# A change to a kernel

A Trainium2 kernel in raw Bass. Each change is traced through the code before it is run; then its result is given, and at the end why.

## The inputs

From the reference program:

~~~python
kernel_name = 'mk_seq_postln_d1_jaxref_r4_c37fb6'
~~~

The reference program's inputs, by name, type and shape:

~~~text
L0_attn_x: float32 [4, 2048, 256]
L0_attn_w_in: float32 [768, 256]
L0_attn_b_in: float32 [768]
L0_attn_w_out: float32 [256, 256]
L0_attn_b_out: float32 [256]
L0_attn_w1: float32 [1024, 256]
L0_attn_b1: float32 [1024]
L0_attn_w2: float32 [256, 1024]
L0_attn_b2: float32 [256]
L0_attn_ln1_g: float32 [256]
L0_attn_ln1_b: float32 [256]
L0_attn_ln2_g: float32 [256]
L0_attn_ln2_b: float32 [256]
L0_ffn_gate_W: float32 [8, 256]
L0_ffn_gate_b: float32 [8]
L0_ffn_wi_W: float32 [1024, 256]
L0_ffn_wi_b: float32 [1024]
L0_ffn_wo_W: float32 [256, 1024]
L0_ffn_wo_b: float32 [256]
L0_ffn_lora_A: float32 [8, 4, 256]
L0_ffn_lora_B: float32 [8, 1024, 4]
~~~

## The kernel

This version passes the check below. Parts that the changes do not touch are left out, as marked.

~~~python
from contextlib import ExitStack
import concourse.bass as bass
from concourse import mybir
F32 = mybir.dt.float32
F32R = mybir.dt.float32r
ALU = mybir.AluOpType
ACT = mybir.ActivationFunctionType
AX = mybir.AxisListType
P = 128
B, T, D = 4, 2048, 256
H, HD = 16, 16
STRIDE = 8
F = 1024
E, R = 8, 4
EPS = 1e-5
NT = T // P
KT = D // P
LAST = B - 1
FT = F // P
NQ = NT // STRIDE
QW = NQ * P
AT = 2
# ... lines 23 to 25 left out
CT = 4
# ... lines 27 to 29 left out
PR = 2 * HD
VW = HD + 1
HROWS = 3 * HD
SROWS = HROWS + 2
HALF = P // 2
UNITS = 2 * NQ
PIECES = T // 512
MPP = NQ * PIECES
# ... lines 38 to 54 stand in the diff
for _b in range(B):
    _beside = ([("F", _b - 1, 3)] if _b else []) + [("M", _b, 1)] + ([("M", _b - 1, 0)] if _b else []) + [("M", _b, 2), ("M", _b, 3)]
# ... lines 57 to 68 left out
def build_steps():
    steps = []
    put = steps.append
    pending = []
    def down(half):
        if len(pending) <= LAG:
            return
        i = pending[0]
        put(("dn", i, half))
        if half == 1:
            pending.pop(0)
            if i % FT == FT - 1:
                put(("sum", i // FT))
# ... lines 82 to 88 left out
    def piece(b, q, part):
# ... lines 90 to 105 left out
        else:
# ... lines 107 to 112 left out
            if q and q + XB - 1 < NA:
                put(("ldx", b, CHUNKS[q + XB - 1]))
    def pieces(b):
# ... lines 116 to 132 stand in the diff
    mine = [0]
    def mx(b):
        m = mine[0]
        if m < PAIRS * MPP:
            put(("mx", b, m // MPP, m % MPP))
            mine[0] += 1
            if m % MPP == MPP - 1:
                put(("ng", b, m // MPP))
# ... lines 141 to 161 stand in the diff
                extra.setdefault(j, []).extend(s)
# ... lines 163 to 219 stand in the diff
        def scores(s):
            put(("sc", b, s // KK, s % KK))
# ... lines 222 to 224 left out
        def weighted(s):
            if s >= 0:
                put(("at", b, s // KK, s % KK))
                if s % KK == KK - 1:
                    put(("or", b, s // KK))
# ... lines 230 to 243 stand in the diff
                put(("kld", b, p + 2))
# ... lines 245 to 254 left out
        def step(s):
            scores(s)
            maxima(s)
# ... lines 258 to 294 stand in the diff
        first, middle, third, last = blocks_of("tail", b)
        def items(k, extra, ended):
# ... lines 297 to 317 stand in the diff
            put(("dn", i, 0))
# ... lines 319 to 336 left out
        mine[0] = 0
# ... lines 338 to 344 left out
for _s in STEPS:
    _kinds[_s[0]] = _kinds.get(_s[0], 0) + 1
    assert _s not in COUNT, _s
    COUNT[_s] = _kinds[_s[0]]
def N(*step):
    return COUNT[step]
# ... lines 351 to 354 left out
for _s in STEPS:
    if _s[0] in ("l2a", "la"):
        LN[_s] = len(LN)
        LN_STEPS.append(_s)
NORMED, FINAL = {}, {}
# ... lines 360 to 371 stand in the diff
for _s in STEPS:
# ... lines 373 to 377 left out
    _banks = []
    if _w == "wt":
        _banks = [bank_of(_s[1])]
    elif _w in ALONE:
        _banks = [UP if _beside else OUT]
    elif _w == "pt":
        _banks = [IN]
    elif _w in ("pk", "pq"):
        _banks = [KQ]
# ... lines 387 to 393 stand in the diff
        _banks = [OUT]
    elif _w == "up" and _s[2] == 0:
        _banks = [UP]
    elif _w == "dn" and _s[1] % FT == 0:
        _banks = [DOWN + _s[2]]
    if _banks:
        BANK[_s] = _banks[0]
# ... lines 401 to 409 left out
for _s in STEPS:
# ... lines 411 to 424 left out
for _s in STEPS:
# ... lines 426 to 435 left out
for _s in STEPS:
    if _s[0] == "kld":
        _k = _s[2] % SLOTS
# ... lines 439 to 450 stand in the diff
    return g
# ... lines 452 to 461 stand in the diff
    with ctx:
        top = [nc.sbuf_base]
        def place(name, shape, dt, at=None):
# ... lines 465 to 468 left out
            if at is None:
                at = -(-top[0] // 32) * 32
# ... lines 471 to 479 left out
        wup_at = -(-top[0] // 32) * 32
# ... lines 481 to 483 left out
        ga = keep("ga", [P, KT, GW], F32R)
# ... lines 485 to 487 left out
        crow = keep("crow", [P, D])
# ... lines 489 to 492 left out
        cols = keep("cols", [P, 64])
# ... lines 494 to 503 left out
        mx = keep("mx", [P, 2, PIECES, UNITS])
# ... lines 505 to 508 left out
        turned_at = -(-top[0] // 32) * 32
        turned = [[keep(f"turned{i}{s}", [P, KT, CW], F32R) for s in "hl"] for i in range(2)]
        hid_at = -(-top[0] // 32) * 32
        hid = [[keep(f"hid{i}{s}", [P, CW], F32R) for s in "hl"] for i in range(RING)]
        rows_at = -(-top[0] // 32) * 32
# ... lines 514 to 516 left out
        us = keep("us", [P, CT, UROWS])
        gcopy = keep("gcopy", [P, CT, GW])
        uall = keep("uall", [P, CT, E + ER])
        pickm = keep("pickm", [P, CT])
        picke = keep("picke", [P, CT, E])
# ... lines 522 to 528 left out
        SLOT = 9216
        kslot = [place(f"kslot{i}", [P, T], F32R, r0 + SLOT * i)[0] for i in range(SLOTS)]
        qslot = [place(f"qslot{i}", [P, QW], F32R, r0 + SLOT * i + 8192)[0] for i in range(SLOTS)]
# ... lines 532 to 546 left out
        def stage(at, limit, *items):
            tiles = []
            for name, shape in items:
                t, at = place(name, shape, F32, at)
                tiles.append(t)
            assert at <= limit, (items, at, limit)
            return tiles
# ... lines 554 to 565 stand in the diff
        y_d = nc.dram_tensor("y_d", [B, P, NQ, STRIDE, D], F32, kind="Internal").ap()
# ... lines 567 to 569 left out
        G1, G2, BIN, B1C, BINS, B1S, QB = 0, 2, 4, 10, 18, 24, 32
        wload = [sem(f"wload{i}") for i in range(13)]
        vturn = sem("vturn")
        p_const, p_ident = sem("p_const"), sem("p_ident")
        d_setup, a_setup, pe_setup = sem("d_setup"), sem("a_setup"), sem("pe_setup")
# ... lines 575 to 591 left out
        vare_done, rstd_done, norm_done, final_done = sem("vare_done"), sem("rstd_done"), sem("norm_done"), sem("final_done")
# ... lines 593 to 597 left out
        maxmm_done, maxr_done, negm_done, negs_done = (
            sem("maxmm_done"), sem("maxr_done"), sem("negm_done"), sem("negs_done"))
# ... lines 600 to 608 left out
        up_done, act_done, hi_done, lo_done = sem("up_done"), sem("act_done"), sem("hi_done"), sem("lo_done")
        half_done, down_done, sum_done = sem("half_done"), sem("down_done"), sem("sum_done")
        gate_done, gatec_done, pick_done = sem("gate_done"), sem("gatec_done"), sem("pick_done")
        pickt_done, ust_done = sem("pickt_done"), sem("ust_done")
# ... lines 613 to 622 left out
        def _(sp):
# ... lines 624 to 647 left out
            def step(what, *a):
# ... lines 649 to 769 left out
                elif what == "fb":
                    h = a[0]
                    _, bb, n = BLOCKS[-1]
                    sp.wait_ge(fnorm_done, AT * (h + 1))
                    sp.dma_start(o_v[bb, :, h, 2 * n:2 * n + 2, :], rows[ROW_OF[len(BLOCKS) - 1]][:, 2 * h:2 * h + 2, :]).then_inc(fst, 16)
                elif what == "st":
                    w, bb, n = BLOCKS[a[0]]
# ... lines 777 to 783 stand in the diff
            for s in STEPS:
# ... lines 785 to 789 left out
        def _(pool):
# ... lines 791 to 793 left out
            for e in range(E):
                nc.gpsimd.memset(rank[:, e:e + 1], float(E - e)).then_inc(p_const, 1)
            pool.wait_ge(p_ident, 1)
            nc.gpsimd.affine_select(out=ident[:], in_=ident[:], compare_op=ALU.not_equal, fill=1.0, base=0,
                                    pattern=[[-1, P]], channel_multiplier=1).then_inc(p_ident, 1)
# ... lines 799 to 807 stand in the diff
                    nc.gpsimd.tensor_tensor(arstd[:, i, :], avare[:, i, :], mhalf[:, 0:AT], ALU.pow).then_inc(arstd_done, 1)
                elif what == "xc":
# ... lines 810 to 812 left out
                    if n > 4:
                        k, v = X1_STORE[(b, c)]
                        pool.wait_ge(x1st[k], v - 16)
# ... lines 816 to 821 stand in the diff
                    pool.wait_ge(anorm_done, AT * N("pb", b, c))
                    pool.wait_ge(xc_done, n)
                    if n == 1:
                        pool.wait_ge(wload[11], 16)
                    nc.gpsimd.tensor_tensor(x_c[:], x_c[:], brow[:, None, :].to_broadcast([P, AT, D]), ALU.add).then_inc(xb_done, 1)
# ... lines 827 to 846 left out
                elif what == "opj":
# ... lines 848 to 851 left out
                    nc.gpsimd.tensor_tensor(xg[:], xg[:], x1, ALU.add).then_inc(xsg_done, 1)
                elif what in ("l2a", "la"):
# ... lines 854 to 864 stand in the diff
                    h = a[0]
                    pool.wait_ge(fvare_done, h + 1)
                    nc.gpsimd.tensor_tensor(arstd[:, h, :], avare[:, h, :], mhalf[:, 0:AT], ALU.pow).then_inc(frstd_done, 1)
# ... lines 868 to 880 left out
        def _(act):
            def group(k):
                    what, i = SG[k]
                    at = bank_of(k)
                    act.wait_ge(pe_setup, k + 1)
# ... lines 886 to 892 stand in the diff
                        nc.scalar.activation(wa[0][:, i, 0:512], bank, ACT.Copy, scale=cols[:, G1 + i:G1 + i + 1]
                                             ).then_inc(a_setup, 1)
                    elif what == "vo":
                        nc.scalar.activation(wa[0][:, i, 512:1024], bank, ACT.Copy, scale=cols[:, G1 + i:G1 + i + 1]
                                             ).then_inc(a_setup, 1)
                    elif what in ("upM", "upF"):
                        kt, half = i // 2, i % 2
                        s = cols[:, G2 + kt:G2 + kt + 1] if what == "upM" else 1.0
                        nc.scalar.activation(wup[what[2]][0][:, kt, 512 * half:512 * half + 512], bank, ACT.Copy,
                                             scale=s).then_inc(a_setup, 1)
                    elif what in ("dnM", "dnF"):
                        nc.scalar.activation(wdn[what[2]][0][:, 2 * i:2 * i + 2, :].rearrange("p k d -> p (k d)"), bank,
                                             ACT.Copy).then_inc(a_setup, 1)
                    elif what == "ga":
                        act.wait_ge(p_const, 2 + E)
                        nc.scalar.activation(ga[:, :, 0:E + ER], ps[:, at, 0:2 * (E + ER)].rearrange(
                            "p (k n) -> p k n", k=KT), ACT.Copy).then_inc(a_setup, 1)
                    elif what == "bst":
# ... lines 911 to 919 stand in the diff
                    setup()
                elif what == "wt":
# ... lines 922 to 1023 left out
        def _(dve):
            chain = [0]
            def link(ins, hold=True):
                chain[0] += 1
                ins.then_inc(d_setup, 1)
                if hold:
                    dve.wait_ge(d_setup, chain[0])
            def setup():
# ... lines 1032 to 1036 left out
                dve.wait_ge(wload[0], 16)
                dve.wait_ge(wload[2], 32)
                for m in range(6):
# ... lines 1040 to 1062 stand in the diff
                def third(i):
                    return lbs[:, :, ER * i:ER * i + ER].rearrange("p m (e r) -> p m e r", r=R)
# ... lines 1065 to 1069 left out
            def group(k):
                what, i = SG[k]
                if what == "bst":
                    return
                dve.wait_ge(pe_setup, k + 1)
                dve.wait_ge(a_setup, casts(k))
                bank = ps[:, bank_of(k), :]
                if what == "crow":
                    link(nc.vector.tensor_tensor(crow[:], bank[:, 0:D], boutr[:], ALU.add), False)
                elif what == "wout":
                    link(nc.vector.tensor_tensor(wo[1][:].rearrange("p k d -> p (k d)"), bank,
                                                 wo[0][:].rearrange("p k d -> p (k d)"), ALU.subtract), False)
                elif what in ("qk", "vo"):
                    o = 0 if what == "qk" else 512
                    link(nc.vector.scalar_tensor_tensor(out=wa[1][:, i, o:o + 512], in0=bank, scalar=cols[:, G1 + i:G1 + i + 1],
                                                        in1=wa[0][:, i, o:o + 512], op0=ALU.mult, op1=ALU.subtract), False)
                elif what == "upM":
                    kt, o = i // 2, 512 * (i % 2)
                    link(nc.vector.scalar_tensor_tensor(out=wup["M"][1][:, kt, o:o + 512], in0=bank,
                                                        scalar=cols[:, G2 + kt:G2 + kt + 1], in1=wup["M"][0][:, kt, o:o + 512],
                                                        op0=ALU.mult, op1=ALU.subtract), False)
                elif what == "upF":
                    kt, o = i // 2, 512 * (i % 2)
                    link(nc.vector.tensor_tensor(wup["F"][1][:, kt, o:o + 512], bank, wup["F"][0][:, kt, o:o + 512],
                                                 ALU.subtract), False)
                elif what in ("dnM", "dnF"):
                    w = wdn[what[2]]
                    link(nc.vector.tensor_tensor(w[1][:, 2 * i:2 * i + 2, :].rearrange("p k d -> p (k d)"), bank,
                                                 w[0][:, 2 * i:2 * i + 2, :].rearrange("p k d -> p (k d)"), ALU.subtract), False)
                elif what == "ga":
                    link(nc.vector.tensor_tensor(
                        ga[:, :, E + ER:GW], bank[:, 0:GW].rearrange("p (k n) -> p k n", k=KT),
                        ga[:, :, 0:E + ER], ALU.subtract), False)
                    lora()
                assert chain[0] == lows(k), (k, chain[0], lows(k))
            def ln_a(k, y):
                j = k % 2
                for i in range(CT):
                    nc.vector.bn_stats(stats[:, j, i, :], y[:, i, :]).then_inc(stat_done, 1)
                dve.wait_ge(stat_done, CT * (k + 1))
# ... lines 1110 to 1116 stand in the diff
                    nc.vector.bn_aggr(mv[:, j, i, :], stats[:, j, i, :]).then_inc(aggr_done, 1)
                dve.wait_ge(aggr_done, CT * (k + 1))
                if k >= 2:
                    dve.wait_ge(rstd_done, k - 1)
                nc.vector.tensor_scalar(vare[:, j, :], mv[:, j, :, 1], EPS, None, ALU.add).then_inc(vare_done, 1)
            def ln_b(k, y):
                j = k % 2
                dve.wait_ge(rstd_done, k + 1)
                for i in range(CT):
                    nc.vector.tensor_scalar(y[:, i, :], y[:, i, :], mv[:, j, i, 0:1], rstd[:, j, i:i + 1],
                                            ALU.subtract, ALU.mult).then_inc(norm_done, 1)
            def pick(k, part):
                g = N("ga", k)
                if part == 0:
# ... lines 1131 to 1169 stand in the diff
                    i = (n - 1) % 2
# ... lines 1171 to 1216 left out
                elif what == "mx":
                    p, j = a[1:]
                    n = N("mx", *a)
                    g = N("ng", b, p)
                    dve.wait_ge(maxmm_done, n)
# ... lines 1222 to 1228 stand in the diff
                    dve.wait_ge(maxr_done, MPP * g)
# ... lines 1230 to 1236 left out
                    best = negm[:].rearrange("p (e t) -> p e t", e=2)
# ... lines 1238 to 1288 left out
                elif what == "tn":
                    k, part = a
# ... lines 1291 to 1293 left out
                elif what == "sum":
# ... lines 1295 to 1301 left out
                    for h in range(2):
                        dve.wait_ge(half_done if h == 0 else down_done, FT * (k + 1))
                        part = flat(y[:, 2 * h:2 * h + 2, :])
                        nc.vector.tensor_tensor(part, part, ps[:, DOWN + h, :], ALU.add).then_inc(sum_done, 1)
# ... lines 1306 to 1312 stand in the diff
                elif what == "fa":
# ... lines 1314 to 1328 left out
                elif what == "fb":
# ... lines 1330 to 1332 left out
                    for t in range(AT):
                        at = AT * h + t
# ... lines 1335 to 1339 left out
        def _(pe):
            mm = nc.tensor.matmul
            def three(o, l, r, start, stop):
                mm(o, l[0], r[0], start=start, stop=False, skip_group_check=True)
                mm(o, l[0], r[1], start=False, stop=False, skip_group_check=True)
# ... lines 1345 to 1351 stand in the diff
                        return nc.tensor.transpose(o[0:n, col:col + rows], src, ident[0:rows, 0:rows])
                    if what == "wout":
                        pe.wait_ge(wload[1], 16)
# ... lines 1355 to 1357 left out
                    elif what == "qk":
                        pe.wait_ge(wload[0], 16)
# ... lines 1360 to 1366 stand in the diff
                            last = mm(o[:, D:2 * D], nwin[:, 4 + m, P * i:P * i + P], wof[:, m, :], start=m == 0, stop=m == 1)
                    elif what == "crow":
                        pe.wait_ge(d_setup, CVB)
                        for m in range(KT):
                            last = mm(o[:, 0:D], cvb[:, m, :], wof[:, m, :], start=m == 0, stop=m == 1)
                    elif what in ("upM", "upF"):
                        pe.wait_ge(wload[4 if what == "upM" else 6], 16)
                        w = nw1 if what == "upM" else nwi
                        kt, half = i // 2, i % 2
# ... lines 1376 to 1392 left out
            def setup():
# ... lines 1394 to 1403 stand in the diff
                        pe.wait_ge(a_setup, casts(a[0]))
                        pe.wait_ge(d_setup, lows(a[0]))
# ... lines 1406 to 1439 left out
            def step(what, *a):
                b = a[0] if a else None
                if what == "setup":
                    setup()
# ... lines 1444 to 1449 stand in the diff
                if what == "pt":
                    n = N("pt", b, a[1])
                    pe.wait_ge(anorm_done, AT * n)
                    for k in range(KT):
                        for i in range(AT):
                            last = nc.tensor.transpose(ps[:, IN, AW * k + P * i:AW * k + P * i + P], xn[i][:, P * k:P * k + P], ident[:])
                    last.then_inc(ta_done, 1)
# ... lines 1457 to 1462 stand in the diff
                            last = three(ps[:, KQ, AW * m:AW * (m + 1)], [w[:, k, D + P * m:D + P * m + P] for w in wa],
                                         [h[:, k, :] for h in t], m == 0 and k == 0, k == KT - 1)
                    last.then_inc(kmm_done, 1)
# ... lines 1466 to 1471 stand in the diff
                                     [w[:, k, 2 * D:2 * D + n] for w in wa], k == 0, k == KT - 1)
# ... lines 1473 to 1481 left out
                elif what == "mx":
                    p, j = a[1:]
                    piece, t = j // NQ, j % NQ
                    if j == 0:
# ... lines 1486 to 1492 stand in the diff
                    pe.wait_ge(negs_done, 2 * N("ng", *a))
                    nc.tensor.transpose(ps[0:2 * UNITS, bank, 0:P], negs[:].rearrange("p e h t -> p (e h t)"), ident[:]
                                        ).then_inc(mturn_done, 1)
                elif what == "sc":
                    p, kk = a[1:]
                    if kk == 0:
                        pe.wait_ge(mcp, 32 * N("mt", b, p))
                    for i in range(2):
                        at = P * (2 * kk + i)
                        for e in range(2):
                            half = slice(HALF * e, HALF * e + SROWS)
# ... lines 1504 to 1506 left out
                elif what == "at":
                    p, kk = a[1:]
                    n = N("at", *a)
                    pe.wait_ge(exp_done, n)
                    for i in range(2):
                        for e in range(2):
                            v = ((2 * kk + i) * H + 2 * p + e) * VW
                            at = PR * (2 * i + e)
# ... lines 1515 to 1565 left out
                elif what == "pi":
# ... lines 1567 to 1569 left out
                    last.then_inc(pickt_done, 1)
                elif what == "up":
                    i, k = a
# ... lines 1573 to 1580 stand in the diff
                                 k == 0, w == "M" and k == KT - 1)
                    if w == "F" and k == KT - 1:
                        if f == 0:
                            pe.wait_ge(ust_done, N("pi", blk))
# ... lines 1585 to 1587 left out
                elif what == "dn":
                    i, h = a
                    blk, f = i // FT, i % FT
                    pe.wait_ge(lo_done, i + 1)
                    for j in range(2):
                        at = P * (2 * h + j)
# ... lines 1594 to 1616 left out
~~~

## The check

Each version is built for the chip and then run in the instruction-level simulator with its race detector on. The run must end, and the outputs must be finite and agree with the reference within bounds. A version can fail by a data race, a semaphore race, a deadlock, NaN or inf, wrong values, a read of memory that it has not written, or a refusal by the build. The simulator fills memory that was never written with NaN and refuses most reads of bytes that still belong to an earlier tile.

## Change 1, to the kernel above

~~~diff
--- before.py
+++ after.py
@@ -38,17 +38,16 @@
 KK = NT // 2
 STEPS_B = PAIRS * KK
 SLOTS = 3
-EARLY = 2 * MPP
 LEAD = MPP + MPP // 2
+EARLY = LEAD
 ER = E * R
 UROWS = 3 * ER + 2
 GW = 2 * (E + ER)
 LAG = 2
 RING = 3
 ROWS = 3
-PICKA, PICKB = 6, 6
-NPICK = PICKA + PICKB
-FIRST, MEND, GROUPS = 6, 14, 25
+NPICK = 12
+FIRST, BIAS_AT, MEND, GROUPS = 6, 10, 14, 25
 CHUNKS = [2, 3, 4, 5, 6, 7, 0, 1]
 PLACE = {c: q for q, c in enumerate(CHUNKS)}
 BLOCKS, PHASE = [], []
@@ -116,17 +115,20 @@
         return [(b, q, part) for q in range(NA) for part in range(3)]
     def out_chain(b):
         return [[("ot", b, PAIRS - 1)], [("ott", b)], [("opj", b)], [("stg", b)]]
-    def after(k, f):
+    def after(k, f, at):
         if k < 0:
             return
+        what = BLOCKS[k][0]
         if f == 2:
             put(("la", k))
-        elif f == 4:
+        if what == "M" and f == at:
             put(("lb", k))
-        elif f == 5:
+        if what == "F" and f in (3, 4):
+            put(("lf", k, f - 3))
+        if f == (at + 1 if what == "M" else 5):
             put(("st", k))
     def rows_in(k, f, at):
-        if f == 0 and BLOCKS[k][0] == "M":
+        if f == (3 if k == 1 else 0) and BLOCKS[k][0] == "M":
             put(("ld", k))
         if f == at and PHASE[k][0] != "tail" and k + 2 < len(BLOCKS) - 1 and BLOCKS[k + 2][0] == "F":
             put(("ld", k + 2))
@@ -141,21 +143,22 @@
     def projection(b):
         blocks = blocks_of("projection", b)
         todo = pieces(b)
-        extra = {}
-        first = 0
+        extra, weights = {}, {}
         if b == 0:
             k = blocks[0]
-            now = {0: (6, 7), 1: (8, 9), 2: (10,), 3: (11,), 4: (12,), 5: (13,)}
+            now = {0: (5, 6, 7), 1: (8, 9)}
             for j in range(9):
                 piece(*todo.pop(0))
                 for g in now.get(j, ()):
                     put(("wt", g))
-                for s in {5: [("l2a", k)], 6: [("l2b", k)], 7: [("tn", k, 0)], 8: [("tn", k, 1), ("pa", b, CHUNKS[4])]}.get(j, []):
+                for s in {5: [("l2a", k), ("bi", 0)], 6: [("l2b", k), ("bi", 1), ("tn", k, 0)], 7: [("tn", k, 1)],
+                          8: [("pa", b, CHUNKS[4])]}.get(j, []):
                     put(s)
-            for j in range(MEND, GROUPS):
-                extra[j - MEND] = [("wt", j)]
+            weights = {0: (10, 11), 1: (12, 13)}
+            for g in range(MEND, GROUPS):
+                weights[2 + g - MEND] = (g,)
             share = [3, 2, 3, 2, 3, 2]
-            early = LEAD
+            twos = (10, 12, 14, 16, 17, 19)
         else:
             k = blocks[1]
             for j, s in enumerate(out_chain(b - 1)):
@@ -163,57 +166,66 @@
             for j, s in {3: [("l2l", k)], 5: [("l2a", k)], 6: [("l2b", k)]}.items():
                 extra.setdefault(j, []).extend(s)
             share = [2] * 7 + [4] + [2] * 4
-            early = EARLY
+            twos = (16, 17, 24, 25, 32, 33)
         n = FT * len(blocks)
         ended = None
         for j in range(n):
             i = FT * blocks[0] + j
             k, f = i // FT, i % FT
-            ready = k + 1 if k + 1 < len(BLOCKS) else None
+            ready = k + 1
+            usual = BLOCKS[ready][0] if not (b and j < FT) else None
             now = [todo.pop(0) for _ in range(min(share[j] if j < len(share) else 0, len(todo)))]
             put(("up", i, 0))
             put(("up", i, 1))
             pending.append(i)
             if now:
                 piece(*now.pop(0))
+            for g in weights.get(j, ()):
+                put(("wt", g))
+            if usual == "F" and f == 7:
+                put(("pi", ready))
             down(0)
+            if usual == "M" and f == 7:
+                put(("tn", ready, 1))
+            if j == n - 1:
+                put(("sc", b, 0, 0))
+                mx(b)
             down(1)
             put(("ev", i))
             if b and j == 7:
-                put(("tn", k + 1, 0))
+                put(("tn", ready, 0))
             if now:
                 piece(*now.pop(0))
             if b and j == 7:
-                put(("tn", k + 1, 1))
+                put(("tn", ready, 1))
             while now:
                 piece(*now.pop(0))
-            after(k - 1, f)
-            rows_in(k, f, 7)
             for s in extra.get(j, []):
                 put(s)
+            if usual == "M":
+                for s in {0 if j >= FT else 2: [("l2l", ready)], 3: [("l2a", ready)], 4: [("l2b", ready)],
+                          6: [("tn", ready, 0)]}.get(f, []):
+                    put(s)
+            elif usual == "F":
+                for s in {2: [("tn", ready, 0)], 3: [("tn", ready, 1), ("xw", ready)], 4: [("ga", ready)],
+                          5: [("pick", ready, 0), ("pick", ready, 1)], 6: [("pick", ready, 2), ("pick", ready, 3)]}.get(f, []):
+                    put(s)
+            after(k - 1, f, 5)
+            rows_in(k, f, 7)
             if ended is None and not todo:
                 ended = j
             if ended is not None:
                 if j == ended + 1:
                     put(("stx", b, CHUNKS[-1]))
-                if j in (ended + 2, ended + 4, ended + 6):
-                    put(("kld", b, (j - ended) // 2 - 1))
-                d = j - ended - 5
-                if d >= 0 and (mine[0] < early) and (d % 3 != 2 or n - j <= early - mine[0]):
+                if j in (ended + 2, ended + 4, ended + 10):
+                    put(("kld", b, (ended + 2, ended + 4, ended + 10).index(j)))
+                if j in twos:
+                    mx(b)
                     mx(b)
                 if j == n - 4:
                     put(("mt", b, 0))
                     put(("mtd", b, 0))
-            if not (b and j < FT):
-                if BLOCKS[ready][0] == "M":
-                    for s in {0 if j >= FT else 2: [("l2l", ready)], 3: [("l2a", ready)], 5: [("l2b", ready)], 6: [("tn", ready, 0)],
-                              7: [("tn", ready, 1)]}.get(f, []):
-                        put(s)
-                else:
-                    for s in {3: [("tn", ready, 0)], 4: [("tn", ready, 1), ("xw", ready)], 5: [("ga", ready)],
-                              6: [("pick", ready, 0), ("pick", ready, 1)], 7: [("pi", ready)]}.get(f, []):
-                        put(s)
-        assert mine[0] == early, mine
+        assert mine[0] == EARLY + 1, mine
     def attention(b):
         blocks = blocks_of("attention", b)
         n = FT * len(blocks)
@@ -230,14 +242,16 @@
         alone = []
         def turns(s):
             p, kk = s // KK, s % KK
-            if p and kk == (1 if len(blocks) == 2 else 3):
+            if p and kk == 1:
                 alone.append([("ot", b, p - 1)])
             if kk == 4 and p + 1 < PAIRS:
                 alone.insert(0, [("mt", b, p + 1), ("mtd", b, p + 1)])
-        def turned_out(s, hook):
-            if alone and (alone[0][0][0] == "mt" or len(blocks) == 2 or s % KK in (0, 7) or not hook):
+        def turned_out(s, taken):
+            if alone and (alone[0][0][0] == "mt" or len(blocks) == 2 or s % KK in (0, 7) or not taken):
                 for one in alone.pop(0):
                     put(one)
+                return True
+            return taken
         def moves(s):
             p, kk = s // KK, s % KK
             if kk == 1 and p and p + 2 < PAIRS:
@@ -258,37 +272,46 @@
             weighted(s - 1)
             turns(s)
             moves(s)
-        s, hook = 0, []
-        ahead = 2 if len(blocks) == 2 else 0
+        s, hook = 1, []
+        places = [(0, 2, 4, 7)] * 2 if len(blocks) == 2 else [(0, 2, 3, 7), (0, 1, 3, 7), (1, 2, 4, 7)]
         for quarter in range(4 * n):
+            ahead = min(2, quarter // 2) if len(blocks) == 2 else 0
             while s < STEPS_B and s * 4 * n <= (quarter + ahead) * STEPS_B:
                 step(s)
                 s += 1
             i, part = FT * blocks[0] + quarter // 4, quarter % 4
             k, f = i // FT, i % FT
             ready = k + 1
+            at = places[k - blocks[0]]
             if part == 0:
                 put(("up", i, 0))
             elif part == 1:
                 put(("up", i, 1))
                 pending.append(i)
-                after(k - 1, f)
+                after(k - 1, f, 4)
                 rows_in(k, f, 6)
+                if f == at[2] + 1:
+                    put(("pick", ready, 1))
+                if f == at[2] + 2:
+                    put(("pick", ready, 3))
             elif part == 2:
                 down(0)
-                hook = {0: [("tn", ready, 0)], 2: [("tn", ready, 1), ("xw", ready)], 4: [("ga", ready)], 7: [("pi", ready)]}.get(f, [])
+                hook = dict(zip(at, ([("tn", ready, 0)], [("tn", ready, 1), ("xw", ready)], [("ga", ready)], [("pi", ready)]))).get(f, [])
+                taken = bool(hook)
+                if hook and hook[0][0] == "pi" and alone and alone[0][0][0] == "mt":
+                    turned_out(s, False)
                 for one in hook:
                     put(one)
                 if not hook:
-                    turned_out(s, hook)
+                    taken = turned_out(s, False)
             else:
                 put(("ev", i))
-                turned_out(s, hook)
+                turned_out(s, taken)
                 down(1)
-                if f == 4:
+                if f == at[2]:
                     put(("pick", ready, 0))
-                if f == 5:
-                    put(("pick", ready, 1))
+                if f == at[2] + 1:
+                    put(("pick", ready, 2))
         assert s == STEPS_B and not alone
         weighted(STEPS_B - 1)
     def tail(b):
@@ -297,21 +320,29 @@
             for f in range(FT):
                 i = FT * k + f
                 put(("up", i, 0))
-                put(("up", i, 1))
                 pending.append(i)
-                down(0)
-                down(1)
+                if f == 0 and BLOCKS[k][0] == "F" and k != first:
+                    down(0)
+                    put(("pi", k))
+                    put(("up", i, 1))
+                    down(1)
+                else:
+                    put(("up", i, 1))
+                    down(0)
+                    if k == first and f == 7:
+                        put(("tn", k + 1, 1))
+                    down(1)
                 put(("ev", i))
-                after(ended, f)
                 for s in extra.get(f, []):
                     put(s)
+                after(ended, f, 4)
         chain = out_chain(b)
         items(first, {0: [("l2l", middle)] + chain[0], 1: chain[1], 2: chain[2], 3: chain[3], 4: [("l2a", middle)],
-                      5: [("ld", middle), ("l2b", middle)], 6: [("tn", middle, 0)], 7: [("tn", middle, 1)]}, first - 1)
+                      5: [("ld", middle), ("l2b", middle)], 6: [("tn", middle, 0)]}, first - 1)
         items(middle, {0: [("ld", third)], 3: [("tn", third, 0)], 4: [("tn", third, 1), ("xw", third)], 5: [("ga", third)],
-                       6: [("pick", third, 0), ("pick", third, 1)], 7: [("pi", third)]}, first)
-        items(third, {2: [("la", middle)], 4: [("lb", middle)], 5: [("tn", last, 0)], 6: [("tn", last, 1), ("xw", last), ("ga", last)],
-                      7: [("pick", last, 0), ("pick", last, 1), ("pi", last)]}, -1)
+                       6: [("pick", third, 0), ("pick", third, 1)], 7: [("pick", third, 2), ("pick", third, 3)]}, first)
+        items(third, {1: [("la", middle)], 3: [("lb", middle)], 4: [("tn", last, 0)], 5: [("tn", last, 1), ("xw", last)],
+                      6: [("ga", last), ("pick", last, 0), ("pick", last, 1)], 7: [("pick", last, 2), ("pick", last, 3)]}, -1)
         items(last, {}, third)
         while pending:
             i = pending.pop(0)
@@ -360,12 +391,16 @@
 for _s in STEPS:
     if _s[0] == "l2b" or (_s[0] == "lb" and BLOCKS[_s[1]][0] == "M"):
         NORMED[_s] = CT * (len(NORMED) + 1)
-    elif _s[0] == "lb":
-        FINAL[_s] = CT * (len(FINAL) + 1)
+    elif _s[0] == "lf":
+        FINAL[_s[1:]] = AT * (len(FINAL) + 1)
 IN, MX, OUT, UP, DOWN, KQ = 3, 2, 4, 5, 6, 2
 ALONE = ("tn", "ga", "pi", "mt", "ot", "ott", "opj")
 def bank_of(k):
-    return k if k < FIRST else OUT + k % 4 if k < MEND else OUT
+    if k < FIRST:
+        return (2, 0, 1, 3, 4, 5)[k]
+    if k < MEND:
+        return OUT + k % 4 if k < BIAS_AT else DOWN + k % 2
+    return OUT
 BANK, EARLIER = {}, {}
 _latest = {}
 _beside = False
@@ -387,7 +422,8 @@
     elif _w == "pv":
         _banks = [_s[3]]
     elif _w == "mx":
-        _banks = [MX, MX + 1]
+        _at = 0 if _s[2] * MPP + _s[3] < EARLY and _s[3] % 2 else MX
+        _banks = [_at, _at + 1]
     elif _w == "sc":
         _banks = [0, 1]
     elif _w == "at" and _s[3] == 0:
@@ -439,12 +475,10 @@
         KCP[_k] += 96 if _s[2] < SLOTS else 64
         KCP_AT[_s[1:]] = KCP[_k]
 KCP = [_n // B for _n in KCP]
-COLS, CVB = 2, 11
-BIAS_AT = 10
-A_FIRST, A_SETUP = 6, 25
+COLS, BIN_DONE, CVB = 2, 9, 16
+A_SETUP = 25
 def setup_groups():
-    g = [("wout", 0)]
-    g += [("qk", k) for k in range(KT)] + [("vo", k) for k in range(KT)] + [("crow", 0)]
+    g = [("qk", k) for k in range(KT)] + [("wout", 0)] + [("vo", k) for k in range(KT)] + [("crow", 0)]
     g += [("upM", i) for i in range(4)] + [("dnM", i) for i in range(4)]
     g += [("dnF", i) for i in range(4)] + [("upF", i) for i in range(4)]
     g += [("ga", 0), ("bst", 0), ("bst", 1)]
@@ -452,10 +486,13 @@
 SG = setup_groups()
 assert len(SG) == GROUPS
 def casts(k):
-    return k + 2 - (k >= 5)
+    return k + 1 + (2 <= k < 5)
 def lows(k):
-    return CVB + 1 + min(k + 1, GROUPS - 2) + 9 * (k >= BIAS_AT) + 5 * (k >= GROUPS - 3)
-D_FIRST, D_SETUP = lows(FIRST - 1), lows(GROUPS - 1)
+    if k < FIRST:
+        return BIN_DONE + (1, 2, 5, 3, 4, 9)[k]
+    return D_FIRST + min(k, GROUPS - 3) - FIRST + 1 + 9 * (k >= BIAS_AT) + 5 * (k >= GROUPS - 3)
+D_FIRST = lows(FIRST - 1)
+D_SETUP = lows(GROUPS - 1)
 def attention_ffn_kernel(nc, x, w_in, b_in, w_out, b_out, w1, b1, w2, b2, ln1_g, ln1_b, ln2_g, ln2_b,
                          gate_W, gate_b, wi_W, wi_b, wo_W, wo_b, lora_A, lora_B, out):
     ctx = ExitStack()
@@ -554,12 +591,12 @@
         half_at = turned_at + (hid_at - turned_at) // 2
         nwin, nwout = stage(turned_at, half_at, ("nwin", [P, 6, D]), ("nwout", [P, KT, D]))
         nw1, = stage(half_at, hid_at, ("nw1", [P, FT, D]))
-        nw2, lnb, wof = stage(hid_at, rows_at, ("nw2", [P, KT, F]), ("lnb", [P, 2, D]), ("wof", [P, KT, D]))
+        lnb, wof = stage(hid_at, rows_at, ("lnb", [P, 2, D]), ("wof", [P, KT, D]))
         nwi, = stage(rows_at + 4 * CT * D, ust_at, ("nwi", [P, FT, D]))
         nlb, nga, lbs, wibc = stage(ust_at, gel_at, ("nlb", [P, E, FT, R]), ("nga", [E + ER, D]), ("lbs", [P, FT, UROWS]),
                                     ("wibc", [P, FT]))
         junk, cvb, boutr, vecs = stage(gel_at, m0, ("junk", [P, D]), ("cvb", [P, KT, P]), ("boutr", [P, D]), ("vecs", [18, P]))
-        nwo, = stage(wup_at, turned_at, ("nwo", [P, KT, F]))
+        nwo, nw2 = stage(wup_at, turned_at, ("nwo", [P, KT, F]), ("nw2", [P, KT, F]))
         ps = ctx.enter_context(nc.psum_tensor("ps", [P, 8, 512], F32))
         x1_d = nc.dram_tensor("x1_d", [B, P, NQ, STRIDE, D], F32, kind="Internal").ap()
         xs_d = nc.dram_tensor("xs_d", [B, P, NQ, STRIDE, D], F32, kind="Internal").ap()
@@ -777,7 +814,7 @@
                     if w == "M":
                         sp.wait_ge(norm_done, NORMED[("lb", a[0])])
                     else:
-                        sp.wait_ge(final_done, FINAL[("lb", a[0])])
+                        sp.wait_ge(final_done, FINAL[(a[0], 1)])
                     k, _ = ROW_STORE[a[0]]
                     dst = y_d if w == "M" else o_v
                     sp.dma_start(dst[bb, :, :, 2 * n:2 * n + 2, :], tiles_of(rows[k][:])).then_inc(rst[k], 16)
@@ -799,9 +836,7 @@
             pool.wait_ge(p_const, 2 + E)
             def step(what, *a):
                 b = a[0] if a else None
-                if what == "setup":
-                    pool.wait_ge(d_setup, D_FIRST)
-                elif what == "pa":
+                if what == "pa":
                     n = N("pa", b, a[1])
                     i = (n - 1) % 2
                     pool.wait_ge(avare_done, n)
@@ -816,6 +851,8 @@
                         pool.wait_ge(xs_done, n - 2)
                     k, v = XLOAD[(b, c)]
                     pool.wait_ge(xld[k], v)
+                    if n == 1:
+                        pool.wait_ge(d_setup, D_FIRST)
                     x1 = tiles_of(x1in[:])[:, :, c % 2, :] if at_first(b, c) else x1o[(n - 1) % 2][:]
                     nc.gpsimd.tensor_tensor(x1, x_c[:], crow[:, None, :].to_broadcast([P, AT, D]), ALU.add
                                             ).then_inc(xc_done, 1)
@@ -854,11 +891,11 @@
                     k = LN[(what, a[0])]
                     pool.wait_ge(vare_done, k + 1)
                     nc.gpsimd.tensor_tensor(rstd[:, k % 2, :], vare[:, k % 2, :], mhalf[:], ALU.pow).then_inc(rstd_done, 1)
-                elif what == "lb" and BLOCKS[a[0]][0] == "F":
+                elif what == "lf":
                     k = LN[("la", a[0])]
                     pool.wait_ge(rstd_done, k + 1)
                     y = rows[ROW_OF[a[0]]]
-                    for i in range(CT):
+                    for i in range(AT * a[1], AT * a[1] + AT):
                         nc.gpsimd.tensor_scalar(y[:, i, :], y[:, i, :], mv[:, k % 2, i, 0:1], rstd[:, k % 2, i:i + 1],
                                                 ALU.subtract, ALU.mult).then_inc(final_done, 1)
                 elif what == "fa":
@@ -886,7 +923,7 @@
                     bank = ps[:, at, :]
                     if what == "wout":
                         nc.scalar.activation(wof[:].rearrange("p k d -> p (k d)"), bank, ACT.Copy).then_inc(a_setup, 1)
-                        act.wait_ge(a_setup, 1)
+                        act.wait_ge(a_setup, casts(k) - 1)
                         nc.scalar.activation(wo[0][:].rearrange("p k d -> p (k d)"), bank, ACT.Copy).then_inc(a_setup, 1)
                     elif what == "qk":
                         act.wait_ge(d_setup, COLS)
@@ -911,9 +948,9 @@
                         nc.scalar.activation(bst[:].rearrange("u (p m) -> u m p", m=FT)[:, 4 * i:4 * i + 4, :],
                                              ps[0:UROWS, at, :].rearrange("u (m p) -> u m p", p=P), ACT.Copy).then_inc(a_setup, 1)
             def setup():
-                for k in range(FIRST):
+                for k in range(FIRST - 1):
                     group(k)
-                act.wait_ge(d_setup, D_FIRST)
+                act.wait_ge(d_setup, BIN_DONE)
             def step(what, *a):
                 b = a[0] if a else None
                 if what == "setup":
@@ -1040,23 +1077,23 @@
                     link(nc.vector.tensor_tensor_reduce(out=junk[:], in0=nwin[:, m, :], in1=lnb[:, 0, :], scale=1.0, scalar=0.0,
                                                         op0=ALU.mult, op1=ALU.add, accum_out=cols[:, BINS + m:BINS + m + 1]))
                 link(nc.vector.tensor_tensor(cols[:, BIN:BIN + 6], cols[:, BIN:BIN + 6], cols[:, BINS:BINS + 6], ALU.add))
+                assert chain[0] == BIN_DONE
+                for k in (0, 1, 3, 4, 2):
+                    group(k)
                 dve.wait_ge(p_const, 2 + E)
                 for k in range(KT):
                     link(nc.vector.tensor_scalar(cvb[:, k, :], vals[:, 0:P], cols[:, BIN + 4 + k:BIN + 5 + k], None, ALU.mult))
                 assert chain[0] == CVB
                 link(nc.vector.tensor_scalar(cols[:, QB:QB + KT], cols[:, BIN:BIN + KT], float(HD) ** -0.5, None, ALU.mult))
-                for k in range(FIRST):
-                    group(k)
-                assert chain[0] == D_FIRST
-                dve.wait_ge(d_setup, D_FIRST)
-                dve.wait_ge(a_setup, A_FIRST)
-            def biases():
-                dve.wait_ge(wload[4], 16)
-                dve.wait_ge(wload[10], 16)
-                for m in range(FT):
+            def biases(half):
+                if half == 0:
+                    dve.wait_ge(wload[4], 16)
+                    dve.wait_ge(wload[10], 16)
+                for m in range(4 * half, 4 * half + 4):
                     link(nc.vector.tensor_tensor_reduce(out=junk[:], in0=nw1[:, m, :], in1=lnb[:, 1, :], scale=1.0, scalar=0.0,
                                                         op0=ALU.mult, op1=ALU.add, accum_out=cols[:, B1S + m:B1S + m + 1]))
-                link(nc.vector.tensor_tensor(cols[:, B1C:B1C + FT], cols[:, B1C:B1C + FT], cols[:, B1S:B1S + FT], ALU.add))
+                if half == 1:
+                    link(nc.vector.tensor_tensor(cols[:, B1C:B1C + FT], cols[:, B1C:B1C + FT], cols[:, B1S:B1S + FT], ALU.add))
             def lora():
                 dve.wait_ge(wload[9], 32)
                 src = nlb[:].rearrange("p e m r -> p m e r")
@@ -1110,7 +1147,7 @@
                 if k >= 2:
                     what, blk = LN_STEPS[k - 2]
                     if what == "la" and BLOCKS[blk][0] == "F":
-                        dve.wait_ge(final_done, FINAL[("lb", blk)])
+                        dve.wait_ge(final_done, FINAL[(blk, 1)])
                     else:
                         dve.wait_ge(norm_done, NORMED[("l2b" if what == "l2a" else "lb", blk)])
                 for i in range(CT):
@@ -1131,39 +1168,40 @@
                     dve.wait_ge(gatec_done, g)
                     if g == 1:
                         dve.wait_ge(wload[12], 32)
-                steps = [NPICK * (g - 1) + PICKA * part]
+                steps = [NPICK * (g - 1) + NPICK // 4 * part]
                 def then(ins, steps=steps):
                     ins.then_inc(pick_done, 1)
                     steps[0] = steps[0] + 1
                     dve.wait_ge(pick_done, steps[0])
-                logits = uall[:, :, 0:E]
+                logits, u2 = uall[:, :, 0:E], uall[:, :, E:]
                 top_of = pickm[:, :, None].to_broadcast([P, CT, E])
                 if part == 0:
                     then(nc.vector.tensor_tensor(uall[:], gcopy[:, :, 0:E + ER], gcopy[:, :, E + ER:GW], ALU.add))
                     then(nc.vector.tensor_tensor(logits, logits, gateb[:, None, :].to_broadcast([P, CT, E]), ALU.add))
                     then(nc.vector.tensor_reduce(pickm[:], logits, AX.X, ALU.max))
+                elif part == 1:
                     then(nc.vector.tensor_tensor(picke[:], logits, top_of, ALU.is_equal))
                     then(nc.vector.tensor_tensor(picke[:], picke[:], rank[:, None, :].to_broadcast([P, CT, E]), ALU.mult))
                     then(nc.vector.tensor_reduce(pickm[:], picke[:], AX.X, ALU.max))
-                    return
-                then(nc.vector.tensor_tensor(picke[:], picke[:], top_of, ALU.is_equal))
-                u4 = uall[:, :, E:].rearrange("p t (e r) -> p t e r", r=R)
-                then(nc.vector.tensor_tensor(u4, u4, picke[:, :, :, None].to_broadcast([P, CT, E, R]), ALU.mult))
-                u2 = uall[:, :, E:]
-                if g > 1:
-                    dve.wait_ge(pickt_done, g - 1)
-                then(nc.vector.tensor_copy(us[:, :, 0:ER].bitcast(F32R), u2))
-                then(nc.vector.tensor_tensor(us[:, :, ER:2 * ER].bitcast(F32R), u2, us[:, :, 0:ER], ALU.subtract))
-                then(nc.vector.tensor_copy(us[:, :, 2 * ER:3 * ER], us[:, :, 0:ER]))
-                then(nc.vector.memset(us[:, :, 3 * ER:], 1.0))
+                elif part == 2:
+                    then(nc.vector.tensor_tensor(picke[:], picke[:], top_of, ALU.is_equal))
+                    u4 = u2.rearrange("p t (e r) -> p t e r", r=R)
+                    then(nc.vector.tensor_tensor(u4, u4, picke[:, :, :, None].to_broadcast([P, CT, E, R]), ALU.mult))
+                    if g > 1:
+                        dve.wait_ge(pickt_done, g - 1)
+                    then(nc.vector.tensor_copy(us[:, :, 0:ER].bitcast(F32R), u2))
+                else:
+                    then(nc.vector.tensor_tensor(us[:, :, ER:2 * ER].bitcast(F32R), u2, us[:, :, 0:ER], ALU.subtract))
+                    then(nc.vector.tensor_copy(us[:, :, 2 * ER:3 * ER], us[:, :, 0:ER]))
+                    then(nc.vector.memset(us[:, :, 3 * ER:], 1.0))
             def step(what, *a):
                 b = a[0] if a else None
                 if what == "setup":
                     setup()
                 elif what == "wt":
-                    if b == BIAS_AT:
-                        biases()
                     group(b)
+                elif what == "bi":
+                    biases(b)
                 elif what == "pa":
                     c = a[1]
                     n = N("pa", b, c)
@@ -1222,7 +1260,8 @@
                     if j == 0 and g > 2:
                         dve.wait_ge(negm_done, g - 2)
                     best = mx[:, p % 2, j // NQ, :].rearrange("p (e t) -> p e t", e=2)
-                    nc.vector.tensor_reduce(best[:, :, j % NQ], ps[:, MX:MX + 2, :], AX.X, ALU.max).then_inc(maxr_done, 1)
+                    at = BANK[(what, *a)]
+                    nc.vector.tensor_reduce(best[:, :, j % NQ], ps[:, at:at + 2, :], AX.X, ALU.max).then_inc(maxr_done, 1)
                 elif what == "ng":
                     p = a[1]
                     g = N("ng", b, p)
@@ -1306,7 +1345,7 @@
                     dve.wait_ge(sum_done, 2 * (k + 1))
                 elif what == "la":
                     ln_a(LN[("la", *a)], rows[ROW_OF[a[0]]])
-                elif what == "lb" and BLOCKS[a[0]][0] == "M":
+                elif what == "lb":
                     ln_b(LN[("la", *a)], rows[ROW_OF[a[0]]])
                 elif what == "pick":
                     pick(*a)
@@ -1345,7 +1384,7 @@
                 return mm(o, l[1], r[0], start=False, stop=stop, skip_group_check=True)
             def group(k):
                     what, i = SG[k]
-                    if k == IN:
+                    if bank_of(k) == IN:
                         pe.wait_ge(tal_done, 1)
                     o = ps[:, bank_of(k), :]
                     def turn(col, src, rows=P, n=P):
@@ -1360,7 +1399,7 @@
                         for m in range(4):
                             last = turn(P * m, nwin[:, m, P * i:P * i + P])
                     elif what == "vo":
-                        pe.wait_ge(a_setup, 1)
+                        pe.wait_ge(a_setup, casts(2) - 1)
                         for m in range(2):
                             turn(P * m, nwin[:, 4 + m, P * i:P * i + P])
                         for m in range(2):
@@ -1394,10 +1433,8 @@
                 pe.wait_ge(wload[3], 64)
                 pe.wait_ge(p_ident, 2)
                 nc.tensor.transpose(ps[:, 7, 0:18], vecs[:], ident[0:18, 0:18]).then_inc(vturn, 1)
-                for k in range(FIRST):
+                for k in range(FIRST - 1):
                     group(k)
-                pe.wait_ge(a_setup, A_FIRST)
-                pe.wait_ge(d_setup, D_FIRST)
             def bank_free(*s):
                 for what, *a in EARLIER.get(s, []):
                     if what == "wt":
@@ -1444,6 +1481,8 @@
                     return
                 bank_free(what, *a)
                 if what == "wt":
+                    if FIRST <= b < BIAS_AT and bank_of(b) < FIRST:
+                        pe.wait_ge(d_setup, lows(bank_of(b)))
                     group(b)
                     return
                 bank = BANK.get((what, *a))
@@ -1457,6 +1496,9 @@
                 elif what == "pk":
                     n = N("pk", b, a[1])
                     t = xt[(n - 1) % 2]
+                    if n == 1:
+                        pe.wait_ge(a_setup, casts(1))
+                        pe.wait_ge(d_setup, lows(1))
                     pe.wait_ge(tal_done, n)
                     for m in range(KT):
                         for k in range(KT):
@@ -1466,6 +1508,9 @@
                 elif what == "pv":
                     c, i = a[1:]
                     t = xt[(N("pk", b, c) - 1) % 2]
+                    if N("pv", b, c, i) == 1:
+                        pe.wait_ge(a_setup, casts(4))
+                        pe.wait_ge(d_setup, lows(2))
                     n = 2 * D if c else D
                     for k in range(KT):
                         last = three(ps[:, i, 0:n], [h[:, k, P * i:P * i + P] for h in t],
@@ -1486,7 +1531,7 @@
                         pe.wait_ge(kcp[p % SLOTS], KCP_AT[(b, p)])
                     for e in range(2):
                         half = slice(HALF * e, HALF * e + HROWS)
-                        last = mm(ps[:, MX + e, :], qslot[p % SLOTS][half, P * t:P * t + P],
+                        last = mm(ps[:, bank + e, :], qslot[p % SLOTS][half, P * t:P * t + P],
                                   kslot[p % SLOTS][half, 512 * piece:512 * piece + 512], start=True, stop=True)
                     last.then_inc(maxmm_done, 1)
                 elif what == "mt":
@@ -1573,8 +1618,8 @@
                     blk, f = i // FT, i % FT
                     w = BLOCKS[blk][0]
                     if a == (0, 0):
-                        pe.wait_ge(a_setup, casts(MEND - 1))
-                        pe.wait_ge(d_setup, lows(MEND - 1))
+                        pe.wait_ge(a_setup, casts(BIAS_AT - 1))
+                        pe.wait_ge(d_setup, lows(BIAS_AT - 1))
                     if f == 0:
                         pe.wait_ge(turnl_done, N("tn", blk, k))
                     last = three(ps[:, UP, :], [t[:, k, P * f:P * f + P] for t in wup[w]], [t[:, k, :] for t in turned[blk % 2]],
~~~

### Trace

1. The diff, in its own order.
- Constants: `EARLY = LEAD`, `NPICK = 12`, and `BIAS_AT` moves up.
- `after` and `rows_in`: F layer norms become `lf` halves, and `ld` of block 1 moves to f = 3.
- `projection`: weight groups, `bi`, `mx` and `kld` are rescheduled, and `("sc", b, 0, 0)` is pulled in.
- `attention` and `tail`: hooks, four `pick` parts, and `pi` between two `up` halves.
- `FINAL`, `bank_of`, and `mx` banks 0/1 or 2/3.
- `SG` order, `casts`, `lows`, and the `d_setup` and `a_setup` thresholds.
- Staging: `nw2` moves under `wup`, while `lnb` and `wof` move to `hid_at`.
- SP, Pool, ACT, DVE and PE: matching waits, with the whole-setup waits removed from PE, ACT, DVE and Pool.

2. Setup order. `SG` is qk 0–1, wout 2, vo 3–4, crow 5, upM 6–9, dnM 10–13, dnF 14–17, upF 18–21, ga 22, bst 23–24, so 25 groups. ACT increments are qk 1 and 2, wout 3 and 4, vo 5 and 6, crow none, upM from 7. `casts` gives 1, 2, 4, 5, 6, 6, 7, and `casts(24)` = 25 = `A_SETUP`. The wait before writing `wo[0]` is `casts(2) - 1` = 3, the `wof` cast. PE waits for 3 before vo reads `wof`. These agree.

3. DVE counts. `BIN_DONE` is 9. Groups 0, 1, 3, 4, 2 give 10, 11, 12, 13, 14, equal to `lows`. Two `cvb` links give 16 = `CVB`, QB gives 17, and crow as `wt 5` gives 18 = `lows(5)`. Groups 6–9 give 19–22. The biases add 4, then 4 + 1, giving 31, and group 10 gives 32; `lows(10)` = 18 + 5 + 9 = 32. At group 22, lora adds 5 and the formula does too. No assert fires.

4. Can `up(0, 0)` start before the biases? PE waits only `lows(9)` = 22. It also waits `turnl_done` for `tn(0)`. DVE order is `bi 0` at j = 5, `bi 1` at j = 6, then `tn`. Each bias link holds DVE on `d_setup`, so its low-part work for `tn` comes after B1C is complete. If `turnl_done` comes from DVE, as the low halves visible elsewhere do, ACT's read of B1C is ordered. Its producer line is left out.

5. Staging. `lnb` (2048 bytes) now lies on `hid[0][0]` and `wof` on `hid[0][1]`. `lnb` is last read by `bi 1`, covered by step 4. `wof` is last read by crow, `wt 5` on PE, before `up(0)` on that in-order queue. `nwo` and `nw2` take 8192 bytes each from `wup_at`. `nwo` survives upM until dnF, so the first 8192 bytes are not M weights. With two halves per letter kept together, `nw2` lies on the F low half, written by upF at 18 or later, after dnM's last read at 13. The `wup` allocation lines are left out.

6. Group banks. 0–5 use 2, 0, 1, 3, 4, 5; 6–9 use 6, 7, 4, 5; 10–13 use 6, 7, 6, 7; later ones use 4. Bank 7 also held the `vecs` transpose. `wt 5` waits `d_setup` 16 before `wt 7` writes there, beyond the column copies. `wt 8` and `wt 9` wait `lows(4)` and `lows(5)`, and a DVE group waits for ACT's cast first, so both readers are done. 10–13 finish being issued at j = 1, and the first `dn` needs three pending, j = 2. Its banks 6 and 7 are tracked through `EARLIER`.

7. PE's barrier after setup is gone. The first `pk` (bank 2) waits `casts(1)` and `lows(1)` = 11, so group 0 is evacuated. The first `pv` waits 6 and 14, covering groups 1 and 2 in banks 0 and 1 and all of `wa`. Does the second `pt` overwrite bank 3 while vo 0 is being read? It waits `anorm_done >= 4`; if DVE makes that after setup, the held `cvb` links cover it. The order of `pb` and `pt` around setup is left out, so a residual doubt stays.

8. Does anything read QB or `crow` early? ACT waits only 9. QB is link 17; PE reaches 18 at `wt 9`, so any `pq` from then on brings the order to ACT. The position of `pq` is left out. Pool's first `xc` waits `D_FIRST` = 18, so `crow` is written; whether a Pool step before `wt 5` queues behind it cannot be read.

9. `mx`. MPP = 8, LEAD = 12. `twos` gives 12, and the extra one at j = n − 1 makes 13, so the assert holds. For b = 0, 15 pieces go by share 3, 2, 3, 2, 3, 2, `ended` = 5, and `kld` comes at 7, 9, 15. Pair 0 runs at 10–16 and pair 1 from 17. For later b the shares reach 24 at j = 10, `kld` comes at 12, 14, 20, and `twos` begins at 16. `mt` at n − 4 follows `ng` of pair 0 in both. The last `mx` has index 12, not below EARLY, so it takes banks 2 and 3 beside `sc` in 0 and 1. PE and DVE both use the assigned bank.

10. Attention starts at s = 1 with `sc` 0 and one `mx` already issued. `weighted(0)` comes from `step(1)`, `turns(0)` and `moves(0)` do nothing, and the loop ends by the same bound. Nothing is skipped or repeated.

11. `pick`. Each part has three `then` calls, with bases 0, 3, 6, 9. In attention, `ga` at `at[2]` precedes part 0, parts 1, 2 follow at +1, part 3 at +2 (at most f = 6), and `pi` at 7. The tail puts `pi` before `up(i, 1)`, which holds the `ust_done` wait. Would `pi` clobber the open UP accumulation there? Only if `_beside` were true; outside attention the alternative is OUT. The toggle lines are left out, but projection's `pi` and `tn` precede the early `sc`, consistent with that split.

12. Layer norms. `lf` runs at f = 3 and 4 with two increments each, FINAL counts by AT, and `st` waits half 1 at f = 5. `la` at f = 2 follows `sum`, produced at f = 1. In the tail `la(middle)` is an extra of f = 1, put after `down(1)`, so `sum` comes first. `lb` at 3 precedes `tn(last, 0)` at 4.

13. Rows. `nwi` covers row buffers 1 and 2; upF's last group is now at j = 9, and `ld(1)` moves to j = 11, behind it in step order. SP's wait is left out, but the move matches the need.

14. No printed line shows a fault. The riskiest new access is ACT's write of `hid[0]` over `lnb`, closed by the held bias links before DVE's part of `tn` and PE's `turnl_done` wait. Doubt remains over the second `pt` on bank 3, Pool's `xc` wait, and the tail's `pi` bank. The forecast is a pass.

Verdict before the run: it passes the check (chance of passing: 70 in 100).

### Result

The version passed the check. It also gave the right result on a Trainium2 chip.

## Why change 1 passed

A near version failed with a data race:

~~~text
RaceCondition: Single-core race (core 0)
READ(nw2_143) without proper synchronization with prior op WRITE(hid0l_91) which is Pool instruction #33, but this READ is only synchronized with Pool instructions through #32.
Prior Instruction I-1266 :  PL TensorTensor wait:S[hi_done]>=1 out=[dt.float32r@hid0l_91_set:[[512, 128], [1, 512]]] in=[dt.float32@gel0_105_set:[[512, 128], [1, 512]], dt.float32r@hid0h_90_set:[[512, 128], [1, 512]]] op=AluOpType.subtract  update:S[lo_done]++1
[cut]
~~~

From that version to this one:

~~~diff
--- before.py
+++ after.py
@@ -592,10 +592,10 @@
         nwin, nwout = stage(turned_at, half_at, ("nwin", [P, 6, D]), ("nwout", [P, KT, D]))
         nw1, = stage(half_at, hid_at, ("nw1", [P, FT, D]))
-        nw2, lnb, wof = stage(hid_at, rows_at, ("nw2", [P, KT, F]), ("lnb", [P, 2, D]), ("wof", [P, KT, D]))
+        lnb, wof = stage(hid_at, rows_at, ("lnb", [P, 2, D]), ("wof", [P, KT, D]))
         nwi, = stage(rows_at + 4 * CT * D, ust_at, ("nwi", [P, FT, D]))
         nlb, nga, lbs, wibc = stage(ust_at, gel_at, ("nlb", [P, E, FT, R]), ("nga", [E + ER, D]), ("lbs", [P, FT, UROWS]),
                                     ("wibc", [P, FT]))
         junk, cvb, boutr, vecs = stage(gel_at, m0, ("junk", [P, D]), ("cvb", [P, KT, P]), ("boutr", [P, D]), ("vecs", [18, P]))
-        nwo, = stage(wup_at, turned_at, ("nwo", [P, KT, F]))
+        nwo, nw2 = stage(wup_at, turned_at, ("nwo", [P, KT, F]), ("nw2", [P, KT, F]))
         ps = ctx.enter_context(nc.psum_tensor("ps", [P, 8, 512], F32))
         x1_d = nc.dram_tensor("x1_d", [B, P, NQ, STRIDE, D], F32, kind="Internal").ap()
~~~

The place most likely to break was `nw2`, the source that the `dnM` groups turn on PE. Groups 10 to 13 used to be issued before `up(0, 0)`, which also waited for `lows(MEND - 1)`. The change puts them at j = 0 and j = 1, after `("up", 0, 0)` and `("up", 0, 1)`, and lowers that wait to `BIAS_AT - 1`. PE therefore still reads `nw2` while the first hidden tile is being made.

In the near version `nw2` began at `hid_at`. Its 8192 bytes per partition cover `hid[0]` and `hid[1]`, at 2048 bytes for each high or low tile. The message names a READ of `nw2` against Pool's WRITE of `hid0l`, which waits `hi_done` >= 1 and raises `lo_done`. The read is likely a `dnM` transpose; the message does not print it.

`stage(wup_at, turned_at, ("nwo", ...), ("nw2", ...))` takes `nw2` off the hidden ring. There it likely lies under an F part of `wup`, written only from group 18, after `dnM` ends at 13. What now lies on `hid[0]`, `lnb` and `wof`, is last read by `biases(1)` and by `crow`, both ahead of the first `up`. The rule, that an overlaid write must be ordered after the last read, comes from the code and the message. The near version on a chip: not run.

The trace in hindsight. The forecast was right. Step 5 decided it: it placed `nw2` under `wup` and put its last read at group 13, before `upF` at 18. It did not say what the move prevents, a read at j = 0 or 1 against the first hidden write, and step 14 named `lnb` as the riskiest access instead.



Step 5 rested on the unprinted order of `wup`, step 4 on an unprinted `turnl_done` producer, and step 14 on a guess that ACT writes `hid[0]`. The simulator pass settles, for the check, the doubts over the second `pt`, the `xc` wait and the tail's `pi` bank. The chip gave the right result.

To carry over. When weight preparation is moved later than the first compute step, list every staging tile those groups still read and check that its bytes are not shared with a buffer which that compute step writes.
